# A change to a kernel

A Trainium2 kernel in raw Bass for eight cores. Each change is traced through the code before it is run; then its result is given, and at the end why.

## The inputs

From the reference program:

~~~python
kernel_name = 'mk_sandwich_d2_jaxref_1024_851b07'
~~~

The reference program's inputs, by name, type and shape, before any split over the cores:

~~~text
L0_attn_x: float32 [16, 2048, 1024]
L0_attn_wq_w: float32 [1024, 1024]
L0_attn_wq_b: float32 [1024]
L0_attn_wk_w: float32 [1024, 1024]
L0_attn_wk_b: float32 [1024]
L0_attn_wv_w: float32 [1024, 1024]
L0_attn_wv_b: float32 [1024]
L0_attn_wo_w: float32 [1024, 1024]
L0_attn_wo_b: float32 [1024]
L0_ffn_W_r: float32 [1024, 1024]
L0_ffn_W_k: float32 [1024, 1024]
L0_ffn_W_v: float32 [1024, 1024]
L0_ffn_mu_r: float32 [1024]
L0_ffn_mu_k: float32 [1024]
L1_attn_Wqkv: float32 [3072, 1024]
L1_attn_Wout: float32 [1024, 1024]
L1_ffn_w_gate: int32 [3072, 1024]
L1_ffn_w_up: int32 [3072, 1024]
L1_ffn_w_down: int32 [1024, 3072]
~~~

## The kernel

This version passes the check below. Parts that the changes do not touch are left out, as marked.

~~~python
import numpy as np
import ml_dtypes
from contextlib import ExitStack
import concourse.bass as bass
import concourse.mybir as mybir
from concourse.bass_utils import run_bass_kernel_spmd
F32 = mybir.dt.float32
BF16 = mybir.dt.bfloat16
I32 = mybir.dt.int32
ALU = mybir.AluOpType
AF = mybir.ActivationFunctionType
AX = mybir.AxisListType.X
NCORES = 8
D = 1024
# ... lines 15 to 17 left out
NSTRIPE = TOK // STRIPE
TPS = 4
NCH = D // 128
H = 16
DH = 64
BS = 256
HID = 3072
# ... lines 25 to 30 left out
class Map:
    def __init__(self, nc, offset, end):
        self.nc, self.at, self.end = nc, offset, end
    def __call__(self, name, shape, dtype):
        size = shape[1] * (4 if dtype == F32 else 2)
        t = self.nc.alloc_sbuf_tensor_at(name, shape, dtype, offset=self.at)
        self.at += -(-size // 32) * 32
        assert self.at <= self.end, (name, self.at, self.end)
        return t[:]
# ... lines 40 to 49 left out
        self.s_xn, self.s_tp, self.s_T = new("xn"), new("x_transposed"), new("xnT")
# ... lines 51 to 75 left out
    def wait_ended(self, e, me, k):
        for name in ("pe", "act", "dve", "pool", "sp"):
            if name != me:
                e.wait_ge(self.s_end[name], k)
    def leave(self, e, me):
        e.drain().then_inc(self.s_end[me], 1)
class Ring:
# ... lines 83 to 85 left out
        self.at = {key: i for i, key in enumerate(self.order)}
        self.read = []
    def bank(self, key):
        return self.banks[self.at[key] % len(self.banks)]
    def take(self, e, key, sem, value):
        i, nb = len(self.read), len(self.banks)
        assert self.order[i] == key, (self.order[i], key)
        if i >= nb:
            e.wait_ge(*self.read[i - nb])
        self.read.append((sem, value))
        return self.banks[i % nb]
class Flow:
    def __init__(self, nc, stack, tag, st, cd, x_in, x_out, k, eps_out=EPS):
        self.tag, self.cd, self.k, self.st = tag, cd, k, st
        self.x_in, self.x_out, self.eps_out = x_in, x_out, eps_out
        self.N0 = 4 * NSTRIPE * k
        self.ident = st.ident
        self.sems = Sems(nc, stack, tag)
        self.s_T, self.s_lno, self.s_ap = st.s_T, st.s_lno, st.s_ap
        self.nbo, self.rso = st.nbo, st.rso
        self.next = None
# ... lines 107 to 115 left out
        st, g = self.st, self.N0 + n
# ... lines 117 to 122 left out
    def dve_stats_in(self, e, n):
        st, g = self.st, self.N0 + n
        q, x = g % 4, st.xbuf(g)
        loaded, count = st.xsem(g)
        e.wait_ge(loaded, count)
        for hh in range(2):
            e.bn_stats(st.sti[:, q * 12 + hh * 6:q * 12 + hh * 6 + 6],
                       x[:, hh * 512:hh * 512 + 512])
        if g >= 4:
            e.wait_ge(st.s_lni, g - 3)
        e.drain()
        e.bn_aggr(st.mvi[:, 2 * q:2 * q + 2],
                  st.sti[:, q * 12:q * 12 + 12]).then_inc(st.s_mvi, 1)
    def pool_params(self, e, mv, rs, nb, q, eps):
        st = self.st
        e.tensor_scalar(st.ve, mv[:, 2 * q + 1:2 * q + 2], eps, None,
                        ALU.add).then_inc(st.s_pp, 1)
# ... lines 140 to 147 left out
        st, g = self.st, self.N0 + n
# ... lines 149 to 152 left out
    def act_xn(self, e, n):
        st, g = self.st, self.N0 + n
        q = g % 4
        e.wait_ge(st.s_lni, g + 1)
        if g >= 4:
            e.wait_ge(st.s_tp, g - 3)
        e.activation(st.xn[g % st.NXN], st.xbuf(g), AF.Identity,
                     bias=st.nbi[:, q:q + 1],
                     scale=st.rsi[:, q:q + 1]).then_inc(st.s_xn, 1)
# ... lines 162 to 172 left out
        st, g = self.st, self.N0 + n
        e.wait_ge(st.s_xn, g + 1)
        self.pe_tr(e, bank, st.xn[g % st.NXN]).then_inc(st.s_tp, 1)
    def act_xT(self, e, n, bank):
        st, g = self.st, self.N0 + n
# ... lines 178 to 180 left out
        e.activation(self.x_cols(n),
                     bank.bitcast(BF16).rearrange("p (c w) -> p c w", c=NCH),
                     AF.Copy).then_inc(st.s_T, 1)
    def sp_x_again(self, e, n):
        st, g = self.st, self.N0 + n
# ... lines 186 to 195 left out
        st, g = self.st, self.N0 + n
# ... lines 197 to 203 left out
        st, g = self.st, self.N0 + n
# ... lines 205 to 207 left out
    def dve_add(self, e, n, halves):
        st, g = self.st, self.N0 + n
# ... lines 210 to 214 left out
        for half in range(2):
            h = xt[:, half * 512:half * 512 + 512]
            e.scalar_tensor_tensor(h, halves[half], st.rso[:, q:q + 1], h,
                                   ALU.mult, ALU.add).then_inc(st.s_ap, 1)
    def act_norm(self, e, n):
# ... lines 220 to 222 left out
        e.activation(o, o, AF.Identity, bias=self.nbo[:, q:q + 1],
                     scale=self.rso[:, q:q + 1]).then_inc(self.s_nrm, 1)
    def dve_final(self, e, n):
        st, g = self.st, self.N0 + n
# ... lines 227 to 229 left out
        e.tensor_tensor(xt, xt, self.outb[n % 2], ALU.add).then_inc(st.s_ap, 2)
    def pool_store(self, e, n):
        st, g = self.st, self.N0 + n
# ... lines 233 to 235 left out
    def dve_norm_out(self, e, n):
        g, o = self.N0 + n, self.outb[n % 2]
        q = g % 4
        e.wait_ge(self.s_lno, g + 1)
        e.tensor_scalar(o, o, self.rso[:, q:q + 1], self.nbo[:, q:q + 1],
                        ALU.mult, ALU.add).then_inc(self.s_nrm, 1)
    def pool_final(self, e, n):
        st, g = self.st, self.N0 + n
# ... lines 244 to 246 left out
        e.tensor_tensor(xt, xt, self.outb[n % 2], ALU.add).then_inc(st.s_ap, 2)
# ... lines 248 to 250 left out
    def pool_load(e, sbuf, dram, cols, sem):
        e.dma_start(sbuf, dram.rearrange("(c p) h -> p c h", p=128)[:, :, cols]
                    ).then_inc(sem, 16)
class L0Attn(Flow):
    def __init__(self, nc, stack, sb, ps, st, cd, x_in, x_out, k):
        P = "p1"
# ... lines 257 to 266 left out
        self.xnT = sb(P + "_xnT", [128, NCH * 512], BF16)
# ... lines 268 to 278 left out
        n = self.sems.new
# ... lines 280 to 284 left out
        self.s_smm, self.s_msk = n("scores"), n("masked")
# ... lines 286 to 289 left out
        self.ring = Ring(self.pj, self.order())
# ... lines 291 to 326 left out
    def sp(self, e):
        cd = self.cd
        for t in range(TPS):
            self.sp_x(e, t)
        e.dma_start(self.bk, cd["l0a_bk"]).then_inc(self.s_b[0], 16)
        e.dma_start(self.bq, cd["l0a_bq"]).then_inc(self.s_b[1], 16)
        e.dma_start(self.mask4, cd["l0mask4"]).then_inc(self.s_b[2], 16)
# ... lines 334 to 351 left out
    def pool(self, e):
# ... lines 353 to 359 left out
        e.dma_start(self.bvb, self.cd["l0a_bvb"]).then_inc(self.s_bb[0], 16)
        self.pool_weight(e, 6)
        self.pool_weight(e, 7)
        e.dma_start(self.bob, self.cd["l0a_bob"]).then_inc(self.s_bb[1], 16)
# ... lines 364 to 383 left out
    def pe_feat(self, e, kind, s, co, w, sem, rel):
        bank = self.ring.take(e, (kind, s, co), rel, 8 * s + co + 1)
# ... lines 386 to 389 left out
        ins.then_inc(sem, 1)
# ... lines 391 to 394 left out
        bank = self.ring.take(e, ("kT", n), self.s_ktm, n + 1)
# ... lines 396 to 402 left out
        bank = self.ring.take(e, ("v", s, k), self.s_vf, 8 * s + k + 1)
# ... lines 404 to 408 left out
    def pe_scores(self, e, n):
# ... lines 410 to 413 left out
        for half in range(2):
            banks = [self.ring.take(e, ("s", n, q), self.s_msk, 4 * n + q + 1)
                     for q in (2 * half, 2 * half + 1)]
            for p in range(4 * half, 4 * half + 4):
                for hi in range(2):
# ... lines 419 to 424 left out
                    if p % 4 == 3:
                        ins.then_inc(self.s_smm, 1)
# ... lines 427 to 485 left out
    def pe(self, e):
        for t in range(TPS):
            self.pe_x(e, t)
        for s in range(NSTRIPE):
            n = 4 * s
            e.wait_ge(self.s_T, self.N0 + n + 4)
# ... lines 492 to 595 left out
    def dve_v(self, e, s, k):
# ... lines 597 to 600 left out
        e.tensor_tensor(self.vst[:, t * D + eh * 512:t * D + eh * 512 + 512],
                        self.ring.bank(("v", s, k)),
                        self.bvb[:, eh * 512:eh * 512 + 512],
                        ALU.add).then_inc(self.s_vf, 1)
    def dve_mask(self, e, n):
        for q in range(4):
            e.wait_ge(self.s_smm, 4 * n + q + 1)
            if n == 0 and q == 0:
                e.wait_ge(self.s_b[2], 16)
            e.tensor_tensor(self.sT[n % 2][:, q * 512:(q + 1) * 512],
                            self.ring.bank(("s", n, q)),
                            self.mask4, ALU.mult).then_inc(self.s_msk, 1)
    def dve_w(self, e, n):
# ... lines 614 to 617 left out
        for eh in range(2):
            h = slice(eh * 512, eh * 512 + 512)
            e.wait_ge(self.s_wmm, 2 * n + eh + 1)
            e.tensor_tensor(o[:, h], self.ring.bank(("w", n, eh)),
                            self.bob[:, h], ALU.add).then_inc(self.s_wf, 1)
# ... lines 623 to 626 left out
    def pe_psum_read(self, e):
        e.wait_ge(self.s_wf, 8 * NSTRIPE)
        e.wait_ge(self.s_T, self.N0 + 4 * NSTRIPE + 4)
# ... lines 630 to 660 left out
class L0Ffn(Flow):
    W, OFF = 528, 16
    def __init__(self, nc, stack, sb, ps, st, cd, x_in, x_out, k):
        P = "p2"
# ... lines 665 to 670 left out
        self.xnT = [sb(P + f"_xnT{i}", [128, NCH * self.W], BF16) for i in range(2)]
# ... lines 672 to 679 left out
        n = self.sems.new
        self.ring = Ring(self.pj, self.order())
# ... lines 682 to 719 left out
    def sp(self, e):
        self.st.wait_ended(e, "sp", self.k)
        e.dma_start(self.mur, self.cd["l0f_mur"]).then_inc(self.s_mu[0], 16)
        e.dma_start(self.muk, self.cd["l0f_muk"]).then_inc(self.s_mu[1], 16)
# ... lines 724 to 778 left out
    def pe_psum_read(self, e):
        e.wait_ge(self.s_T, self.N0 + 4 * NSTRIPE + 4)
# ... lines 781 to 799 left out
        bank = self.ring.take(e, ("k", s, co), self.s_krel, 8 * s + co + 1)
# ... lines 801 to 869 left out
    def act(self, e):
        self.st.wait_ended(e, "act", self.k)
        for s in range(NSTRIPE):
# ... lines 873 to 895 left out
            for t in range(1, TPS):
# ... lines 897 to 908 left out
                if more and t == 1:
                    self.act_xn(e, n + 11)
# ... lines 911 to 916 left out
    def dve_carry(self, e, u):
# ... lines 918 to 925 left out
        else:
            e.wait_ge(self.s_T, self.N0 + 4 * u)
# ... lines 928 to 930 left out
    def dve_d(self, e, u, c0, c1):
        if c0 == 0:
            e.wait_ge(self.s_T, self.N0 + 4 * u + 4)
# ... lines 934 to 937 left out
        e.tensor_tensor(
            self.dT.rearrange("p (c w) -> p c w", c=NCH)[:, c0:c1, :],
            x[:, c0:c1, self.OFF:self.OFF + 512],
            x[:, c0:c1, self.OFF - 1:self.OFF + 511],
            ALU.subtract).then_inc(self.s_d, c1 - c0)
    def dve_mix_r(self, e, u, c0, c1):
        x = self.x3(u)
        e.wait_ge(self.s_d, 8 * u + c1)
        if u >= 2:
            e.wait_ge(self.s_rmm, 8 * (u - 1))
        for c in range(c0, c1):
            e.scalar_tensor_tensor(
# ... lines 950 to 952 left out
                ALU.mult, ALU.add).then_inc(self.s_xr, 1)
    def dve_mix_k(self, e, u, c0, c1):
# ... lines 955 to 957 left out
        for c in range(c0, c1):
            e.scalar_tensor_tensor(
# ... lines 960 to 962 left out
                ALU.mult, ALU.add).then_inc(self.s_xk, 1)
    def dve_out(self, e, n):
        s, t = n // 4, n % 4
        o = self.outb[n % 2]
        if n >= 2:
            e.wait_ge(self.s_ap, 2 * (self.N0 + n) - 2)
        for eh in range(2):
            h = slice(eh * 512, eh * 512 + 512)
            e.wait_ge(self.s_vmm, 2 * n + eh + 1)
            e.wait_ge(self.s_rs, 2 * n + eh + 1)
            e.tensor_tensor(o[:, h], self.ring.bank(("v", n, eh)),
                            self.rsig[n % 2][:, h], ALU.mult).then_inc(self.s_out, 1)
# ... lines 975 to 978 left out
    def dve(self, e):
# ... lines 980 to 984 left out
        self.dve_stats_in(e, 4)
        e.wait_ge(self.s_mu[1], 16)
        self.dve_mix_k(e, 0, 0, NCH)
        self.dve_stats_in(e, 5)
        self.dve_carry(e, 1)
        self.dve_stats_in(e, 6)
        self.dve_stats_in(e, 7)
        for s in range(NSTRIPE):
            nxt, more, n = s + 1 < NSTRIPE, s + 2 <= NSTRIPE, 4 * s
            if more:
                self.dve_stats_in(e, n + 8)
# ... lines 996 to 998 left out
            if more:
                self.dve_stats_in(e, n + 9)
# ... lines 1001 to 1004 left out
            if more:
                self.dve_stats_in(e, n + 10)
                self.dve_stats_in(e, n + 11)
# ... lines 1008 to 1011 left out
class L1Attn(Flow):
    def __init__(self, nc, stack, sb, ps, st, cd, x_in, x_out, k):
# ... lines 1014 to 1020 stand in the diff
        super().__init__(nc, stack, P, st, cd, x_in, x_out, k)
# ... lines 1022 to 1029 stand in the diff
        self.otm = [sb(P + f"_otm{i}", [128, 2 * D], BF16) for i in range(2)]
        self.ofm = [sb(P + f"_ofm{i}", [128, D], BF16) for i in range(2)]
        self.outb = [sb(P + f"_out{i}", [128, D], F32) for i in range(2)]
# ... lines 1033 to 1038 left out
        n = self.sems.new
# ... lines 1040 to 1042 left out
        self.s_mm, self.s_ev = n("dense_mm"), n("dense_evicted")
        self.s_sw = [n("swapped0"), n("swapped1")]
        self.s_rot = n("rotated")
        self.s_smm, self.s_max, self.s_exp = n("scores"), n("max"), n("exp")
# ... lines 1047 to 1052 stand in the diff
    def dense_start(s):
        return 0 if s < 0 else 24 if s == 0 else 52 + 32 * (s - 1)
# ... lines 1055 to 1058 left out
    def g_v(self, u, t, eh):
        k = 2 * t + eh
        if u == 0:
            return 16 + k
        return self.dense_start(u - 1) + 16 + (4 if u >= 2 else 0) + k + (
            4 if k >= 4 else 0)
# ... lines 1065 to 1075 left out
    def order(self):
        for co in range(NCH):
            yield "d", self.g_q(0, co)
        for co in range(NCH):
            yield "d", self.g_k(0, co)
            if co % 2 == 1:
                yield "x", 4 + co // 2
        for k in range(8):
            yield "d", self.g_v(0, k // 2, k % 2)
        for s in range(NSTRIPE):
# ... lines 1086 to 1093 stand in the diff
    @staticmethod
    def slot_tr(s, j):
        if j in (5, 7, 9, 13) and s + 2 <= NSTRIPE:
            return [("x", 4 * s + 8 + (5, 7, 9, 13).index(j))]
        if j in (2, 3) and s >= 1:
            return [("o", s - 1, j)]
# ... lines 1100 to 1105 stand in the diff
        if j in (12, 13):
            return [self.g_w(s, j - 12, eh) for eh in range(2)]
# ... lines 1108 to 1114 left out
        return [self.g_v(s + 1, t, eh) for eh in range(2)]
    def own_cols(self, n):
        t = n % 4
        return self.xnT[(n // 4) % 2].rearrange("p (c w) -> p c w", c=NCH)[
            :, :, t * 128:t * 128 + 128]
    def act_wait_xnT(self, e, u):
        if u >= 2:
            e.wait_ge(self.s_mm, self.g_v(u - 2, 3, 1) + 1)
    def sp_swap(self, e, u, r):
# ... lines 1124 to 1126 left out
        if i >= 2:
            e.wait_ge(self.s_rot, i - 1)
# ... lines 1129 to 1132 left out
    def sp(self, e):
        self.st.wait_ended(e, "sp", self.k)
        e.dma_start(self.cmask, self.cd["l1cmask"]).then_inc(self.s_tab[2], 16)
# ... lines 1136 to 1163 left out
    def pool_weight(self, e, i):
        w, d, j = ((self.wqkv, "l1a_wqkvT", i) if i < 6 else
                   (self.wout, "l1a_woutT", i - 6))
        cols = slice(j * 512, j * 512 + 512)
        self.pool_load(e, w.rearrange("p (c h) -> p c h", c=NCH)[:, :, cols],
                       self.cd[d], cols, self.s_w[i])
    def pool_tables(self, e):
        e.dma_start(self.cosT, self.cd["l1cos"]).then_inc(self.s_tab[0], 16)
        e.dma_start(self.ssT, self.cd["l1sin"]).then_inc(self.s_tab[1], 16)
# ... lines 1173 to 1175 left out
    def pool(self, e):
        for n in range(4, 8):
            self.pool_params_in(e, n)
        self.st.wait_ended(e, "pool", self.k)
        self.pool_weight(e, 6)
# ... lines 1181 to 1186 stand in the diff
                self.pool_params_in(e, n)
            if s >= 1:
# ... lines 1189 to 1192 left out
            if s >= 1:
                self.pool_params_out(e, 4 * s - 2)
                self.pool_params_out(e, 4 * s - 1)
                self.pool_out(e, 4 * s - 2)
# ... lines 1197 to 1209 stand in the diff
    def pe_bank(self, e, g):
        return self.ring.take(e, ("d", g), self.s_ev, g + 1)
    def pe_x(self, e, n):
        self.pe_xT(e, n, self.ring.take(e, ("x", n), self.s_T, self.N0 + n + 1))
    def pe_o(self, e, s, t):
        b = t // 2
        bank = self.ring.take(e, ("o", s, t), self.s_ofm, 4 * s + t + 1)
# ... lines 1217 to 1219 left out
    def pe_qk(self, e, u, co, woff, g):
        if u == 0 and co % 4 == 0:
            e.wait_ge(self.s_w[(woff + co * 128) // 512], 16)
        bank = self.pe_bank(e, g)
        for c in range(NCH):
            o = c * self.W3 + woff + co * 128
            ins = e.matmul(bank, self.wqkv[:, o:o + 128],
                           self.xnT[u % 2][:, c * 512:(c + 1) * 512],
                           start=(c == 0), stop=(c == NCH - 1))
        ins.then_inc(self.s_mm, 1)
    def pe_v(self, e, u, t, eh):
        if u == 0 and t == 0:
            e.wait_ge(self.s_w[4 + eh], 16)
        bank = self.pe_bank(e, self.g_v(u, t, eh))
        for c in range(NCH):
            o = c * self.W3 + 2 * D + eh * 512
            ins = e.matmul(bank,
                           self.xnT[u % 2][:, c * 512 + t * 128:c * 512 + t * 128 + 128],
                           self.wqkv[:, o:o + 512],
                           start=(c == 0), stop=(c == NCH - 1))
        ins.then_inc(self.s_mm, 1)
    def pe_w(self, e, s, t, eh):
# ... lines 1242 to 1245 left out
        bank = self.pe_bank(e, self.g_w(s, t, eh))
        for c in range(NCH):
            ins = e.matmul(bank, self.ofm[t % 2][:, c * 128:(c + 1) * 128],
                           self.wout[:, c * D + eh * 512:c * D + eh * 512 + 512],
                           start=(c == 0), stop=(c == NCH - 1))
        ins.then_inc(self.s_mm, 1)
    def pe_scores(self, e, i):
        s, j = i // 16, i % 16
        b, p = j // 8, j % 8
        if j == 0:
            e.wait_ge(self.s_rot, 4 * s + 4)
# ... lines 1257 to 1261 left out
        for hi in range(2):
            r = slice(64 * hi, 64 * hi + 64)
            q, k = self.qrot[s % 2][r, :], self.krot[s % 2][r, :]
# ... lines 1265 to 1267 left out
        for hi in range(2):
            r = slice(64 * hi, 64 * hi + 64)
            q, k = self.qrot[s % 2][r, :], self.krot[s % 2][r, :]
# ... lines 1271 to 1273 left out
        for hi in range(2):
            for c0 in (0, 256):
                ins = e.matmul(
                    self.psc[:, hi * 512 + c0:hi * 512 + c0 + 128], self.ident,
                    self.cmask, start=False, stop=(c0 == 256))
        ins.then_inc(self.s_smm, 1)
# ... lines 1280 to 1288 left out
    def pe_values(self, e, i):
# ... lines 1290 to 1292 left out
        if p == 0:
            e.wait_ge(self.s_ev, self.g_v(s, 2 * b + 1, 1) + 1)
# ... lines 1295 to 1299 left out
        for hi in range(2):
# ... lines 1301 to 1306 left out
            out = self.po[:, 130 + hi * 65:130 + hi * 65 + 65]
            e.matmul(out, pt[:, o + 128:o + 256], v[0], start=True, stop=False)
# ... lines 1309 to 1315 stand in the diff
    def pe(self, e):
        self.prev.pe_psum_read(e)
        e.wait_ge(self.s_T, self.N0 + 4)
# ... lines 1319 to 1327 left out
        for s in range(NSTRIPE):
            nxt = s + 1 < NSTRIPE
            for j in range(16):
# ... lines 1331 to 1341 left out
                if j < 4 and nxt:
                    if j == 0:
                        e.wait_ge(self.s_T, self.N0 + 4 * s + 8)
# ... lines 1345 to 1356 left out
                    for eh in range(2):
                        self.pe_w(e, s, j - 12, eh)
# ... lines 1359 to 1370 stand in the diff
    def act_raw(self, e, u, r, co, g):
        i = 4 * u + r
        e.wait_ge(self.s_mm, g + 1)
        if i >= 2 and co % 4 == 0:
            e.wait_ge(self.s_rot, i - 1)
        e.activation(self.raw[i % 2][:, (co % 4) * 512:(co % 4) * 512 + 512],
                     self.ring.bank(("d", g)), AF.Copy,
                     scale=DH ** -0.5 if r < 2 else 1.0).then_inc(self.s_ev, 1)
    def act_v(self, e, u, t, eh):
        g = self.g_v(u, t, eh)
        e.wait_ge(self.s_mm, g + 1)
        if u >= 2 and eh == 0:
            e.wait_ge(self.s_omm, 16 * (u - 1))
        e.activation(
            self.v1[u % 2].rearrange("p (t h c) -> p t h c", t=TPS, h=H)
            [:, t, 8 * eh:8 * eh + 8, 0:64],
            self.ring.bank(("d", g)).rearrange("p (h c) -> p h c", c=64),
            AF.Copy).then_inc(self.s_ev, 1)
    def act_w(self, e, s, t, eh):
        g, n = self.g_w(s, t, eh), 4 * s + t
        e.wait_ge(self.s_mm, g + 1)
        if n >= 2 and eh == 0:
            e.wait_ge(self.s_ap, 2 * (self.N0 + n) - 2)
        e.activation(self.outb[n % 2][:, eh * 512:eh * 512 + 512],
                     self.ring.bank(("d", g)), AF.Copy).then_inc(self.s_ev, 1)
# ... lines 1396 to 1400 left out
    def act_exp(self, e, i):
# ... lines 1402 to 1405 left out
        for hi in range(2):
            for qt, (c0, c1) in enumerate(((0, 128), (128, 384))):
                ins = e.activation(
                    self.prob[i % 2][:, hi * 384 + c0:hi * 384 + c1],
# ... lines 1410 to 1415 stand in the diff
            self.act_raw(e, 0, co // 4, co, self.g_q(0, co))
            if co % 2 == 1:
                self.act_xn(e, 4 + co // 2)
        for co in range(NCH):
            self.act_raw(e, 0, 2 + co // 4, co, self.g_k(0, co))
            if co % 2 == 1:
                self.act_xT(e, 4 + co // 2, self.ring.bank(("x", 4 + co // 2)))
# ... lines 1423 to 1425 left out
        for s in range(NSTRIPE):
            nxt = s + 1 < NSTRIPE
            for j in range(16):
# ... lines 1429 to 1432 left out
                if j in (3, 5, 7, 12) and s + 2 <= NSTRIPE:
                    self.act_xn(e, 4 * s + 8 + (3, 5, 7, 12).index(j))
                for key in self.slot_tr(s, j):
                    if key[0] == "x":
                        self.act_xT(e, key[1], self.ring.bank(key))
# ... lines 1438 to 1450 left out
                    for eh in range(2):
                        self.act_w(e, s, j - 12, eh)
# ... lines 1453 to 1459 stand in the diff
    def rope_parts(self, u, r):
        i, off = 4 * u + r, (u % (NSTRIPE // 2)) * 512
        dst = (self.qrot if r < 2 else self.krot)[u % 2][
# ... lines 1463 to 1468 left out
        return i, dst, raw, swp, cos, sin
    def dve_rope_cos(self, e, u, r):
        i, dst, raw, swp, cos, sin = self.rope_parts(u, r)
# ... lines 1472 to 1476 left out
        if u >= 2:
            e.wait_ge(self.s_smm, 16 * (u - 1))
        e.tensor_tensor(dst, raw, cos, ALU.mult)
    def dve_rope_sin(self, e, u, r):
        i, dst, raw, swp, cos, sin = self.rope_parts(u, r)
        e.wait_ge(self.s_sw[i % 2], 64 * (i // 2 + 1))
        e.tensor_tensor(swp, swp, sin, ALU.mult)
        e.drain()
        e.tensor_tensor(dst, dst, swp, ALU.add).then_inc(self.s_rot, 1)
    def dve_max(self, e, i):
        e.wait_ge(self.s_smm, i + 1)
# ... lines 1488 to 1495 left out
    def dve_norm(self, e, i):
# ... lines 1497 to 1506 left out
        e.tensor_tensor(
# ... lines 1508 to 1510 left out
            ALU.mult).then_inc(self.s_on, 1)
    def dve_ofm(self, e, s, t):
        e.wait_ge(self.s_otp, 4 * s + t + 1)
        if t >= 2:
            e.wait_ge(self.s_mm, self.g_w(s, t - 2, 1) + 1)
        elif s >= 1:
            e.wait_ge(self.s_mm, self.g_w(s - 1, t + 2, 1) + 1)
        e.tensor_copy(self.ofm[t % 2],
                      self.ring.bank(("o", s, t)).bitcast(BF16)).then_inc(
                          self.s_ofm, 1)
    def dve_stats(self, e, n):
        s, t = n // 4, n % 4
        for eh in range(2):
# ... lines 1524 to 1529 stand in the diff
        self.st.wait_ended(e, "dve", self.k)
        for i in range(2):
# ... lines 1532 to 1537 left out
        for s in range(NSTRIPE):
            nxt, more, prv = s + 1 < NSTRIPE, s + 2 <= NSTRIPE, s >= 1
            n = 4 * s + 8
            for j in range(16):
                i = 16 * s + j
                self.dve_max(e, i)
                if i >= 2:
                    self.dve_norm(e, i - 2)
# ... lines 1546 to 1551 stand in the diff
                    self.dve_stats(e, 4 * s - {0: 3, 7: 2, 8: 1}[j])
                if j == 1 and prv:
                    self.dve_norm_out(e, 4 * s - 3)
                if j == 9 and prv:
                    self.dve_norm_out(e, 4 * s - 1)
                if j in (2, 5, 9, 11) and nxt:
                    self.dve_rope_cos(e, s + 1, (2, 5, 9, 11).index(j))
                if j in (4, 6, 12, 13) and nxt:
                    self.dve_rope_sin(e, s + 1, (4, 6, 12, 13).index(j))
                if j in (1, 3, 5, 10) and more:
                    self.dve_stats_in(e, n + (1, 3, 5, 10).index(j))
                if j == 14:
# ... lines 1564 to 1590 stand in the diff
        self.pd = [ps(P + f"_pd{i}", [128, 512], F32) for i in range(3)]
# ... lines 1592 to 1599 stand in the diff
        return self.xnT.rearrange("p (c w) -> p c w", c=NCH)[
            :, :, t * 128:t * 128 + 128]
    def act_wait_xnT(self, e, u):
        e.wait_ge(self.s_umm, 24 * u)
    def sp(self, e):
        for s in range(NSTRIPE):
            if s + 1 < NSTRIPE:
                for t in range(TPS):
# ... lines 1608 to 1626 stand in the diff
            if s + 1 < NSTRIPE:
                for t in range(TPS):
                    self.pool_params_in(e, 4 * s + 4 + t)
            for t in range(TPS):
                self.pool_params_out(e, 4 * s + t)
                self.pool_store(e, 4 * s + t)
# ... lines 1633 to 1656 stand in the diff
                e.wait_ge(self.s_umm, i + 1)
                e.wait_ge(self.s_sil, i + 1)
# ... lines 1659 to 1666 stand in the diff
                for eh in range(2):
                    e.wait_ge(self.s_dmm, 2 * n + eh + 1)
                    self.dve_stats_out(e, n, eh, banks[eh])
                self.dve_aggr_out(e, n)
                self.dve_add(e, n, banks)
    def pe_x(self, e, n):
# ... lines 1673 to 1698 stand in the diff
                        self.pe_x(e, 4 * s + 4 + t)
                    g = 8 * s + 2 * t + eh
                    if g >= 3:
                        e.wait_ge(self.s_ap, 2 * self.N0 + g - 2)
                    for hc in range(self.NHC):
                        if t == 0 and eh == 0:
                            e.wait_ge(self.s_ha, 24 * s + hc + 1)
                            if s == 0 and hc % 6 == 0:
                                e.wait_ge(self.s_wd[hc // 6], 16)
                        ins = e.matmul(
                            self.pd[g % 3],
                            self.hact[hc][:, t * 128:t * 128 + 128],
                            self.wd[hc // 6][:, (hc % 6) * D + eh * 512:
                                             (hc % 6) * D + eh * 512 + 512],
                            start=(hc == 0), stop=(hc == self.NHC - 1))
                    ins.then_inc(self.s_dmm, 1)
SB0, ARENA, SB1 = 16512, 16512 + 26112, 229344
W2 = ARENA
P1_AT = ARENA + 49216
W3 = SB1 - 57344
P2_AT = ARENA + 49216
class Placer:
    def __init__(self, nc, offset, end, own):
        self.row = Map(nc, offset, end)
        self.own = own
    def __call__(self, name, shape, dtype):
        for prefix, at in self.own:
            if name.startswith(prefix):
                return at(name, shape, dtype)
        return self.row(name, shape, dtype)
def _host_prep(inputs):
# ... lines 1730 to 1768 left out
    shared["l1f_wgT"] = T(np.asarray(inputs["L1_ffn_w_gate"]))
    shared["l1f_wuT"] = T(np.asarray(inputs["L1_ffn_w_up"]))
    shared["l1f_wdT"] = T(np.asarray(inputs["L1_ffn_w_down"]))
# ... lines 1772 to 1787 left out
W_SHAPES = {
# ... lines 1789 to 1795 left out
    "l1f_wgT": ([D, HID], I32), "l1f_wuT": ([D, HID], I32),
    "l1f_wdT": ([HID, D], I32),
# ... lines 1798 to 1802 left out
def build_program():
    nc = bass.Bass("TRN2", target_bir_lowering=False)
    stack = ExitStack()
    cd = {}
# ... lines 1807 to 1812 stand in the diff
    xs = [x_first] + [nc.dram_tensor(f"xmid{k}", [TOK, D], F32,
                                     kind="Internal").ap()
                      for k in range(3)] + [y_last]
    xnt1 = Map(nc, P1_AT, P1_AT + 8448)
    xnt2 = Map(nc, P1_AT, P1_AT + 8448)
    xnt2b = Map(nc, P1_AT + 8448, P1_AT + 16896)
    xnt3 = Map(nc, P1_AT, P1_AT + 8448)
# ... lines 1820 to 1826 stand in the diff
        Placer(nc, P1_AT + 8448, SB1, [("p1_xnT", xnt1)]),
        Placer(nc, P2_AT + 16896, W3,
               [("p2_xnT0", xnt2), ("p2_xnT1", xnt2b), ("p2_w", w2), ("p2_mu", w2)]),
# ... lines 1830 to 1839 stand in the diff
        with ExitStack() as own:
            def ps(n, shape, dt, own=own):
                return own.enter_context(nc.psum_tensor(n, shape, dt))[:]
            passes.append(cls(nc, stack, places[k], ps, st, cd, xs[k], xs[k + 1], k))
    for a, b in zip(passes, passes[1:]):
        a.next, b.prev = b, a
    with nc.Block() as blk:
# ... lines 1847 to 1868 left out
        def _(e):
            e.dma_start(st.ident, cd["ident"]).then_inc(st.s_ident, 16)
# ... lines 1871 to 1875 left out
def kernel(**inputs):
# ... lines 1877 to 1881 left out
    for c in range(NCORES):
        m = {n: shared[n] for n in W_SHAPES}
        m["x_in"] = x[c]
        in_maps.append(m)
# ... lines 1886 to 1888 left out
~~~

## The check

Each version is built for the chip and then run in the instruction-level simulator with its race detector on. The run must end, and the outputs must be finite and agree with the reference within bounds. A version can fail by a data race, a semaphore race, a deadlock, NaN or inf, wrong values, a read of memory that it has not written, or a refusal by the build. The simulator fills memory that was never written with NaN and refuses most reads of bytes that still belong to an earlier tile.

## Change 1, to the kernel above

~~~diff
--- before.py
+++ after.py
@@ -1014,7 +1014,6 @@
         P = "p3"
         self.W3 = 3 * D
         self.wqkv = sb(P + "_wqkv", [128, NCH * self.W3], BF16)
-        self.wout = sb(P + "_wout", [128, NCH * D], BF16)
         self.cosT = sb(P + "_cos", [128, SEQLEN], BF16)
         self.ssT = sb(P + "_ss", [128, SEQLEN], BF16)
         self.cmask = sb(P + "_cmask", [128, 128], BF16)
@@ -1022,8 +1021,11 @@
         self.xnT = [sb(P + f"_xnT{i}", [128, NCH * 512], BF16) for i in range(2)]
         self.raw = [sb(P + f"_raw{i}", [128, 2048], BF16) for i in range(2)]
         self.swp = [sb(P + f"_swp{i}", [128, 2048], BF16) for i in range(2)]
-        self.qrot = [sb(P + f"_qrot{i}", [128, NCH * 512], BF16) for i in range(2)]
-        self.krot = [sb(P + f"_krot{i}", [128, NCH * 512], BF16) for i in range(2)]
+        self.qrot, self.krot = [], []
+        for i in range(2):
+            self.qrot.append(sb(P + f"_qrot{i}", [128, NCH * 512], BF16))
+            self.krot.append(sb(P + f"_krot{i}", [128, NCH * 512], BF16))
+        self.wout = sb(P + "_wout", [128, NCH * D], BF16)
         self.v1 = [sb(P + f"_v{i}", [128, TPS * H * 65], BF16) for i in range(2)]
         self.prob = [sb(P + f"_prob{i}", [128, 768], BF16) for i in range(2)]
         self.probT = [sb(P + f"_probT{i}", [128, 768], BF16) for i in range(2)]
@@ -1047,6 +1049,7 @@
         self.s_pt, self.s_pte = n("probT"), n("probT_evicted")
         self.s_omm, self.s_on = n("values"), n("normed")
         self.s_nrm = n("out_normed")
+        self.s_th, self.s_cv = n("tanh"), n("weights_converted")
         self.s_otp, self.s_ofm = n("o_transposed"), n("ofm")
         self.ring = Ring(self.pj, self.order())
     @staticmethod
@@ -1086,8 +1089,12 @@
             for j in range(16):
                 yield from self.slot_tr(s, j)
                 yield from (("d", g) for g in self.slot_dense(s, j))
+                for hc in self.slot_fill(s, j):
+                    yield from (("g", hc), ("u", hc))
+        yield from (("g", 9), ("u", 9), ("g", 10), ("u", 10))
         for t in (2, 3):
             yield "o", NSTRIPE - 1, t
+        yield from (("g", 11), ("u", 11))
         for t in (2, 3):
             for eh in range(2):
                 yield "d", self.g_w(NSTRIPE - 1, t, eh)
@@ -1100,6 +1107,11 @@
         if j in (10, 11):
             return [("o", s, j - 10)]
         return []
+    @staticmethod
+    def slot_fill(s, j):
+        if s + 1 < NSTRIPE or j not in (3, 6, 7, 8, 9, 10, 11, 14, 15):
+            return []
+        return [(3, 6, 7, 8, 9, 10, 11, 14, 15).index(j)]
     def slot_dense(self, s, j):
         if j in (4, 5):
             return [self.g_w(s - 1, j - 2, eh) for eh in range(2)] if s >= 1 else []
@@ -1181,6 +1193,13 @@
         self.pool_weight(e, 7)
         for s in range(NSTRIPE):
             n, more = 4 * s + 8, s + 2 <= NSTRIPE
+            if s == NSTRIPE - 1:
+                e.wait_ge(self.s_cv, 16 * 12)
+                e.wait_ge(self.s_mm, self.g_v(s, 3, 1) + 1)
+                e.wait_ge(self.s_rot, 4 * NSTRIPE)
+                for i in range(3):
+                    self.next.pool_w_in(e, i)
+                self.next.pool_w_gate(e, 3)
             if s >= 1:
                 self.pool_params_out(e, 4 * s - 3)
             if more:
@@ -1197,13 +1216,13 @@
                 self.pool_out(e, 4 * s - 1)
             if more:
                 self.pool_params_in(e, n + 3)
-            if s == NSTRIPE - 1:
-                e.wait_ge(self.s_mm, self.g_v(s, 3, 1) + 1)
-                e.wait_ge(self.s_rot, 4 * NSTRIPE)
-                for b in range(2):
-                    self.next.pool_w_in(e, b)
+            if s < 6:
+                for i in (2 * s, 2 * s + 1):
+                    self.next.pool_convert(e, i, self.s_cv)
             self.pool_params_out(e, 4 * s)
             self.pool_out(e, 4 * s)
+        e.wait_ge(self.s_smm, 16 * NSTRIPE)
+        self.next.pool_w_up(e, 3)
         for n in range(4 * NSTRIPE - 3, 4 * NSTRIPE):
             self.pool_params_out(e, n)
             self.pool_out(e, n)
@@ -1309,7 +1328,12 @@
             ins = e.matmul(out, pt[:, o + 256:o + 384], v[1], start=False,
                            stop=True)
         ins.then_inc(self.s_omm, 1)
+    def pe_fill(self, e, hc):
+        nx = self.next
+        nx.pe_gate(e, 0, hc, self.ring.take(e, ("g", hc), nx.s_sil, hc + 1))
+        nx.pe_up(e, 0, hc, self.ring.take(e, ("u", hc), nx.s_ha, hc + 1))
     def pe_psum_read(self, e):
+        e.wait_ge(self.next.s_ha, 12)
         e.wait_ge(self.s_ev, self.g_w(NSTRIPE - 1, 3, 1) + 1)
         e.wait_ge(self.s_T, self.N0 + 4 * NSTRIPE + 4)
         e.wait_ge(self.s_on, 16 * NSTRIPE)
@@ -1359,12 +1383,17 @@
                 elif j >= 14 and nxt:
                     for eh in range(2):
                         self.pe_v(e, s + 1, j - 12, eh)
+                for hc in self.slot_fill(s, j):
+                    self.pe_fill(e, hc)
         n = 16 * NSTRIPE
         self.pe_values(e, n - 2)
         self.pe_probT(e, n - 1)
+        self.pe_fill(e, 9)
         self.pe_values(e, n - 1)
+        self.pe_fill(e, 10)
         for t in (2, 3):
             self.pe_o(e, NSTRIPE - 1, t)
+        self.pe_fill(e, 11)
         for t in (2, 3):
             for eh in range(2):
                 self.pe_w(e, NSTRIPE - 1, t, eh)
@@ -1410,6 +1439,13 @@
                     self.psc[:, hi * 512 + c0:hi * 512 + c1], AF.Exp,
                     bias=self.nmx[:, m + 2 * qt + hi:m + 2 * qt + hi + 1])
         ins.then_inc(self.s_exp, 1)
+    def act_fill(self, e, hc):
+        nx = self.next
+        e.wait_ge(nx.s_gmm, hc + 1)
+        if hc >= 2:
+            e.wait_ge(nx.s_ha, hc - 1)
+        e.activation(nx.silu[hc % 2], self.ring.bank(("g", hc)), AF.Tanh,
+                     scale=0.5 / 127.0).then_inc(self.s_th, 1)
     def act(self, e):
         self.st.wait_ended(e, "act", self.k)
         for co in range(NCH):
@@ -1453,7 +1489,11 @@
                 elif j >= 14 and nxt:
                     for eh in range(2):
                         self.act_v(e, s + 1, j - 12, eh)
+                for hc in self.slot_fill(s, j):
+                    self.act_fill(e, hc)
         self.act_probT(e, 16 * NSTRIPE - 1)
+        for hc in range(9, 12):
+            self.act_fill(e, hc)
         for t in (2, 3):
             for eh in range(2):
                 self.act_w(e, NSTRIPE - 1, t, eh)
@@ -1524,6 +1564,17 @@
             e.wait_ge(self.s_ev, self.g_w(s, t, eh) + 1)
             self.dve_stats_out(e, n, eh, self.outb[n % 2][:, eh * 512:eh * 512 + 512])
         self.dve_aggr_out(e, n)
+    def dve_fill(self, e, hc):
+        nx = self.next
+        sl = nx.silu[hc % 2]
+        e.wait_ge(self.s_th, hc + 1)
+        e.scalar_tensor_tensor(sl, sl, 1.0, self.ring.bank(("g", hc)),
+                               ALU.add, ALU.mult).then_inc(nx.s_sil, 1)
+        e.wait_ge(nx.s_sil, hc + 1)
+        e.wait_ge(nx.s_umm, hc + 1)
+        e.scalar_tensor_tensor(nx.hact[hc], sl, 0.5 / 127.0,
+                               self.ring.bank(("u", hc)),
+                               ALU.mult, ALU.mult).then_inc(nx.s_ha, 1)
     def dve(self, e):
         for n in range(4, 8):
             self.dve_stats_in(e, n)
@@ -1546,6 +1597,8 @@
                 for key in self.slot_tr(s, j):
                     if key[0] == "o":
                         self.dve_ofm(e, key[1], key[2])
+                for hc in self.slot_fill(s, j - 1):
+                    self.dve_fill(e, hc)
                 if j in (0, 7, 8) and prv:
                     if j == 8:
                         self.dve_norm_out(e, 4 * s - 2)
@@ -1564,27 +1617,33 @@
                     self.dve_stats(e, 4 * s)
                 if j == 15:
                     self.dve_norm_out(e, 4 * s)
+        self.dve_fill(e, 8)
         self.dve_norm(e, 16 * NSTRIPE - 2)
+        self.dve_stats(e, 4 * NSTRIPE - 3)
+        self.dve_fill(e, 9)
         self.dve_norm(e, 16 * NSTRIPE - 1)
+        self.dve_norm_out(e, 4 * NSTRIPE - 3)
+        self.dve_fill(e, 10)
         for t in (2, 3):
             self.dve_ofm(e, NSTRIPE - 1, t)
-        for n in range(4 * NSTRIPE - 3, 4 * NSTRIPE):
+        self.dve_fill(e, 11)
+        for n in range(4 * NSTRIPE - 2, 4 * NSTRIPE):
             self.dve_stats(e, n)
             self.dve_norm_out(e, n)
 class L1Ffn(Flow):
     def __init__(self, nc, stack, sb, ps, st, cd, x_in, x_out, k):
         P = "p4"
         self.NHC = HID // 128
-        self.wg = [sb(P + f"_wg{i}", [128, NCH * 768], BF16) for i in range(4)]
-        self.wu = [sb(P + f"_wu{i}", [128, NCH * 768], BF16) for i in range(4)]
+        self.wg, self.wu = [], []
+        for i in range(4):
+            self.wg.append(sb(P + f"_wg{i}", [128, NCH * 768], BF16))
+            self.wu.append(sb(P + f"_wu{i}", [128, NCH * 768], BF16))
         self.wd = [sb(P + f"_wd{i}", [128, 6 * D], BF16) for i in range(4)]
         super().__init__(nc, stack, P, st, cd, x_in, x_out, k,
                          eps_out=EPS * 127.0 ** 4)
         self.xnT = sb(P + "_xnT", [128, NCH * 512], BF16)
-        first = sb(P + "_hfirst", [128, 4 * 512], BF16)
-        rest = sb(P + "_hrest", [128, (self.NHC - 4) * 512], BF16)
-        self.hact = [first[:, c * 512:(c + 1) * 512] for c in range(4)] + [
-            rest[:, c * 512:(c + 1) * 512] for c in range(self.NHC - 4)]
+        hact = sb(P + "_hact", [128, self.NHC * 512], BF16)
+        self.hact = [hact[:, c * 512:(c + 1) * 512] for c in range(self.NHC)]
         self.silu = [sb(P + f"_sl{i}", [128, 512], F32) for i in range(2)]
         self.pg = [ps(P + f"_pg{i}", [128, 512], F32) for i in range(4)]
         self.ptr = ps(P + "_ptr", [128, 512], F32)
@@ -1592,8 +1651,8 @@
         n = self.sems.new
         self.s_gmm, self.s_umm, self.s_dmm = n("gmm"), n("umm"), n("dmm")
         self.s_sil, self.s_ha = n("silu"), n("hact")
-        self.s_wg = [n(f"wg{i}") for i in range(4)]
-        self.s_wu = [n(f"wu{i}") for i in range(4)]
+        self.s_wg = [n(f"wg{i}") for i in range(5)]
+        self.s_wu = [n(f"wu{i}") for i in range(5)]
         self.s_wd = [n(f"wd{i}") for i in range(4)]
     def own_cols(self, n):
         t = n % TPS
@@ -1608,19 +1667,34 @@
                     self.sp_x(e, 4 * s + 4 + t)
             for t in range(TPS):
                 self.sp_x_again(e, 4 * s + t)
-    def pool_w_in(self, e, b):
-        for w, d, sem in ((self.wg[b], "l1f_wgT", self.s_wg[b]),
-                          (self.wu[b], "l1f_wuT", self.s_wu[b])):
-            self.pool_load(e, w.rearrange("p (c h) -> p c h", c=NCH),
-                           self.cd[d], slice(b * 768, b * 768 + 768), sem)
+    PIECES = ((0, 384), (384, 768), (768, 1536), (1536, 2304), (2304, 3072))
+    FIRST = 12
+    def pool_convert(self, e, i, sem):
+        w, b = i // 4, i % 4
+        q = ((slice(None), slice(b * 768, b * 768 + 768)) if w < 2 else
+             (slice(b * 768, b * 768 + 768), slice(None)))
+        src = self.cd[("l1f_wgT", "l1f_wuT", "l1f_wdT")[w]]
+        dst = self.cd[("wg16", "wu16", "wd16")[w]]
+        e.dma_start(dst[q], src[q]).then_inc(sem, 16)
+    def pool_w_piece(self, e, i, ws, dram, sems):
+        c0, c1 = self.PIECES[i]
+        b = c0 // 768
+        self.pool_load(e, ws[b].rearrange("p (c h) -> p c h", c=NCH)[
+            :, :, c0 - b * 768:c1 - b * 768], self.cd[dram], slice(c0, c1), sems[i])
+    def pool_w_gate(self, e, i):
+        self.pool_w_piece(e, i, self.wg, "wg16", self.s_wg)
+    def pool_w_up(self, e, i):
+        self.pool_w_piece(e, i, self.wu, "wu16", self.s_wu)
+    def pool_w_in(self, e, i):
+        self.pool_w_gate(e, i)
+        self.pool_w_up(e, i)
     def pool_w_out(self, e, b):
         self.pool_load(e, self.wd[b].rearrange("p (c d) -> p c d", c=6),
-                       self.cd["l1f_wdT"][b * 768:b * 768 + 768, :],
+                       self.cd["wd16"][b * 768:b * 768 + 768, :],
                        slice(0, D), self.s_wd[b])
     def pool(self, e):
         self.st.wait_ended(e, "pool", self.k)
-        for b in range(2, 4):
-            self.pool_w_in(e, b)
+        self.pool_w_in(e, 4)
         for b in range(4):
             self.pool_w_out(e, b)
         for s in range(NSTRIPE):
@@ -1633,24 +1707,23 @@
         for r in range(2):
             e.wait_ge(self.st.s_st[r], 16 * 8 * NSTRIPE)
     def act(self, e):
-        self.st.wait_ended(e, "act", self.k)
-        for s in range(NSTRIPE):
-            for hc in range(self.NHC):
+        for s in range(NSTRIPE):
+            for hc in range(0 if s else self.FIRST, self.NHC):
                 i = 24 * s + hc
                 e.wait_ge(self.s_gmm, i + 1)
                 if i >= 2:
                     e.wait_ge(self.s_ha, i - 1)
                 e.activation(self.silu[hc % 2], self.pg[(2 * hc) % 4], AF.Silu,
                              scale=1.0 / 127.0).then_inc(self.s_sil, 1)
-                if s + 1 < NSTRIPE and hc in (7, 11, 15, 19):
-                    self.act_xn(e, 4 * s + 4 + (hc - 7) // 4)
+                at = (7, 11, 15, 19) if s else (13, 15, 18, 21)
+                if s + 1 < NSTRIPE and hc in at:
+                    self.act_xn(e, 4 * s + 4 + at.index(hc))
             if s + 1 < NSTRIPE:
                 for t in range(TPS):
                     self.act_xT(e, 4 * s + 4 + t, self.ptr)
     def dve(self, e):
-        self.st.wait_ended(e, "dve", self.k)
-        for s in range(NSTRIPE):
-            for hc in range(self.NHC):
+        for s in range(NSTRIPE):
+            for hc in range(0 if s else self.FIRST, self.NHC):
                 i = 24 * s + hc
                 if s >= 1 and hc == 0:
                     e.wait_ge(self.s_dmm, 8 * s)
@@ -1659,8 +1732,9 @@
                 e.tensor_tensor(self.hact[hc],
                                 self.pg[(2 * hc + 1) % 4],
                                 self.silu[hc % 2], ALU.mult).then_inc(self.s_ha, 1)
-                if s + 1 < NSTRIPE and hc in (4, 8, 12, 16):
-                    self.dve_stats_in(e, 4 * s + 4 + (hc - 4) // 4)
+                at = (4, 8, 12, 16) if s else (12, 14, 16, 19)
+                if s + 1 < NSTRIPE and hc in at:
+                    self.dve_stats_in(e, 4 * s + 4 + at.index(hc))
             for t in range(TPS):
                 n = 4 * s + t
                 banks = [self.pd[(2 * n + eh) % 3] for eh in range(2)]
@@ -1673,26 +1747,32 @@
         if n >= 5:
             e.wait_ge(self.s_T, self.N0 + n)
         self.pe_xT(e, n, self.ptr)
+    def pe_half(self, e, hc, w, sem, bank):
+        for c in range(NCH):
+            o = c * 768 + (hc % 6) * 128
+            ins = e.matmul(bank, w[hc // 6][:, o:o + 128],
+                           self.xnT[:, c * 512:(c + 1) * 512],
+                           start=(c == 0), stop=(c == NCH - 1))
+        ins.then_inc(sem, 1)
+    def pe_gate(self, e, s, hc, bank):
+        if hc == 0:
+            e.wait_ge(self.s_T, self.N0 + 4 * s + 4)
+        if s == 0 and hc in (0, 3, 6, 12, 18):
+            e.wait_ge(self.s_wg[(0, 3, 6, 12, 18).index(hc)], 16)
+        self.pe_half(e, hc, self.wg, self.s_gmm, bank)
+    def pe_up(self, e, s, hc, bank):
+        if s == 0 and hc in (0, 3, 6, 12, 18):
+            e.wait_ge(self.s_wu[(0, 3, 6, 12, 18).index(hc)], 16)
+        self.pe_half(e, hc, self.wu, self.s_umm, bank)
     def pe(self, e):
         self.prev.pe_psum_read(e)
         for s in range(NSTRIPE):
-            e.wait_ge(self.s_T, self.N0 + 4 * s + 4)
-            for hc in range(self.NHC):
+            for hc in range(0 if s else self.FIRST, self.NHC):
                 i = 24 * s + hc
-                if s == 0 and hc % 6 == 0:
-                    e.wait_ge(self.s_wg[hc // 6], 16)
-                    e.wait_ge(self.s_wu[hc // 6], 16)
-                for w, sem, rel, bank in (
-                        (self.wg, self.s_gmm, self.s_sil, self.pg[(2 * hc) % 4]),
-                        (self.wu, self.s_umm, self.s_ha, self.pg[(2 * hc + 1) % 4])):
-                    if i >= 2:
-                        e.wait_ge(rel, i - 1)
-                    for c in range(NCH):
-                        o = c * 768 + (hc % 6) * 128
-                        ins = e.matmul(bank, w[hc // 6][:, o:o + 128],
-                                       self.xnT[:, c * 512:(c + 1) * 512],
-                                       start=(c == 0), stop=(c == NCH - 1))
-                    ins.then_inc(sem, 1)
+                e.wait_ge(self.s_sil, i - 1)
+                self.pe_gate(e, s, hc, self.pg[(2 * hc) % 4])
+                e.wait_ge(self.s_ha, i - 1)
+                self.pe_up(e, s, hc, self.pg[(2 * hc + 1) % 4])
             for t in range(TPS):
                 for eh in range(2):
                     if s + 1 < NSTRIPE and eh == t // 3:
@@ -1807,6 +1887,8 @@
     for name in sorted(W_SHAPES):
         shp, dt = W_SHAPES[name]
         cd[name] = nc.dram_tensor(name, shp, dt, kind="ExternalInput").ap()
+    for name, shp in (("wg16", [D, HID]), ("wu16", [D, HID]), ("wd16", [HID, D])):
+        cd[name] = nc.dram_tensor(name, shp, BF16, kind="Internal").ap()
     st = Stream(nc, stack, Map(nc, SB0, ARENA))
     x_first = nc.dram_tensor("x_in", [TOK, D], F32, kind="ExternalInput").ap()
     y_last = nc.dram_tensor("y", [TOK, D], F32, kind="ExternalOutput").ap()
@@ -1820,7 +1902,8 @@
     xnt4 = Map(nc, P1_AT, P1_AT + 8448)
     w2 = Map(nc, W2, W2 + 49216)
     w3 = Map(nc, W3, SB1)
-    w4a = Map(nc, W3, SB1)
+    w4a = Map(nc, W3 + 8192, SB1)
+    hact = Map(nc, P1_AT + 8704, P1_AT + 33280)
     w4 = Map(nc, ARENA, P1_AT)
     w4b = Map(nc, ARENA, P1_AT)
     places = [
@@ -1830,10 +1913,10 @@
         Placer(nc, P1_AT + 8448, W3,
                [("p3_xnT0", xnt3), ("p3_wqkv", w3), ("p3_cos", w3), ("p3_ss", w3),
                 ("p3_wout", w4), ("p3_qrot", w4), ("p3_krot", w4)]),
-        Placer(nc, P1_AT + 8448, W3,
-               [("p4_xnT", xnt4), ("p4_wg0", w4a), ("p4_wu0", w4a),
-                ("p4_wg1", w4a), ("p4_wu1", w4a), ("p4_hfirst", w4a),
-                ("p4_sl", w4a), ("p4_wg", w4b), ("p4_wu", w4b)]),
+        Placer(nc, P1_AT + 33280, W3 + 8192,
+               [("p4_xnT", xnt4), ("p4_hact", hact), ("p4_wg0", w4a),
+                ("p4_wu0", w4a), ("p4_wg1", w4a), ("p4_wu1", w4a),
+                ("p4_wg", w4b), ("p4_wu", w4b)]),
     ]
     passes = []
     for k, cls in enumerate((L0Attn, L0Ffn, L1Attn, L1Ffn)):
~~~

### Trace

1. Hunks in order.
- P3 SBUF: `wout` now follows `qrot0, krot0, qrot1, krot1`. New semaphores are `s_th` and `s_cv`.
- Ring order and `slot_fill`: nine gate/up pairs in the last P3 stripe, three more after it.
- Pool P3: conversions, earlier weight loads, a late `pool_w_up(e, 3)`.
- PE, ACT and DVE of P3: `pe_fill`, `act_fill`, `dve_fill`; the DVE tail is reordered.
- P4: allocation order, one `hact`, five weight semaphores, BF16 DRAM copies, `FIRST = 12`. `wait_ended` is removed from `act` and `dve`.
- - DRAM tensors `wg16`, `wu16`, `wd16`; `w4a` starts at `W3 + 8192`; new map `hact`.

2. Addresses. ARENA is 42624, P1_AT 91840, W3 172000, SB1 229344. The w3 map is 57344 bytes: wqkv takes 49152, which leaves 8192 for the two tables, consistent with SEQLEN 2048, four stripes and NSTRIPE 8.
- P3 w4: qrot0 42624, krot0 50816, qrot1 59008, krot1 67200, wout 75392 to 91776. The end is 91840, so it fits.
- P4 w4a starts at 180192 with four tiles of 12288 and ends at 229344, exactly SB1. Allocation order wg0, wu0, wg1, wu1 matches.
- P4 w4b: wg2 42624, wu2 54912, wg3 67200, wu3 79488 to 91776. It fits.
- P4 hact: 100544 + 24576 = 125120, exactly its end.
- P4 row: wd 125120 to 174272, silu to 178368, limit 180192. No refusal for space.

3. What does hact lie over? P3's row starts at 100288: cmask 256 bytes, then xnT1 100544, raw0 108736, raw1 112832, swp0 116928, swp1 121024, ending at 125120. So hact[0..7] covers xnT1 and hact[8..11] covers raw0. Is stripe 7's xnT1 still read? Its readers are the q, k and v matmuls of u=7, the last being `self.pe_v(e, s + 1, j - 12, eh)` at s=6, j=15. `dve_fill` waits `nx.s_umm`, incremented by later PE matmuls, and MATMULs complete in program order. For raw0, the swap DMA read is covered by `e.wait_ge(self.s_sw[i % 2], 64 * (i // 2 + 1))` on the same DVE queue, one stripe earlier. Both overlaps are ordered.

4. Silu at 174272 to 178368 lies inside wqkv. `act_fill` first waits `nx.s_gmm`, which PE raises only after every wqkv matmul. P4's xnT shares xnT0's bytes; it is filled for n=32..35 during s=6, after u=6 was consumed, and `pe_gate` at hc=0 waits `self.N0 + 4 * s + 4`.

5. Early weight loads at s=7. `e.wait_ge(self.s_mm, self.g_v(s, 3, 1) + 1)` and `s_rot` at 32 retire wqkv, cos and ss, so pieces 0 to 2 may land. wg2 covers qrot0 and half of krot0: does any score still read them? Stripe 7 reads index 1. Stripe 6's scores end with i=111; that call site is left out, but the tail (`pe_values(n - 2)`, `pe_probT(n - 1)`) points to scores running ahead of them, before the v matmuls at j=15. wu2 covers krot0's rest and qrot1; `self.s_smm` at 128 closes that. wg3 and wu3 cover krot1 and wout and are loaded after `wait_ended`, as is wd over v1 and the other P3 buffers.

6. DRAM copies. Conversions run at s=0..5, two each, i=0..11, each adding 16. The wait `16 * 12` asks for the full total, so a partial count of one DMA cannot satisfy it. The Trainium skill says a casting DMA must come from GpSimd; `pool_convert` is on Pool. All readers of the copies follow on Pool. The split 0..3, 4..7, 8..11 covers wg, wu and wd.

7. Weight semaphores. Pieces begin at hc 0, 3, 6, 12, 18, matching the index tuple. Fills need pieces 0 to 2; P4 starts at 12 with piece 3, then 18 with piece 4. All five are loaded for both gate and up.

8. Values. ACT gives tanh(g/254); DVE gives (tanh+1)·g and then times 0.5/127 times u, equal to silu(g/127)·u. Each DVE instruction has one PSUM input, as the Trainium skill requires, and the fp32 in-place write meets equal addresses. The second DVE instruction waits `nx.s_sil` at hc+1, so the same-engine read is guarded. ACT reuse of a silu slot waits `nx.s_ha` at hc-1, two fills back.

9. Can two engines' increments of `s_sil` mix? DVE makes 1 to 12, ACT 13 onward. ACT at i=12 waits `s_gmm` 13, and PE reaches that matmul only after `e.wait_ge(self.next.s_ha, 12)`. DVE's twelve are then complete. `s_ap` passes from Pool to DVE likewise: P4's first add needs `s_dmm`, hence wd, which Pool issues after its P3 end.

10. Ring and deadlock. The number of `pj` banks is left out; psc takes two, and four is taken here. In slot 3 come o(6,3), g0, u0; slot 5's first w waits g0's release, given by DVE at j=4. Slot 8's g3 waits g1, released at DVE j=7. Slot 10: u5 waits g4; DVE at j=10 first does `dve_ofm(7,0)`, whose transpose PE issued ahead of g5. Slot 11 has the same form.
Tail: g10 waits g8, the first DVE tail item. o2 waits g9, and before `dve_fill(9)` stand only norm 126 and stats 29. g11 waits g10, which DVE handles before the ofm pair; w(3,0) waits g11, handled after it. PE's tail matches the ring's order key by key.

11. Pool as a link in a cycle: it waits for all scores before params 29. The scores need DVE and ACT up to slot 15; DVE's norm_out 28 uses params 28, already issued. DVE norm_out 29 stands before fill 10, and Pool reaches params 29 once scores 127 and norm_out 28 are done. No cycle.

12. Removed waits in P4 `act` and `dve`. ACT touches silu and st.xn, guarded by `s_gmm`, `s_ha`, `s_tp`. DVE touches hact[12..23] over raw0's end, raw1 and swp, which rope finished with in stripe 6. PSUM: pg, ptr and pd are written only after `pe_psum_read`, which includes fills, evictions and norms. Counts hold: `s_umm` reaches 12 + 12 = 24 before stripe 1's `act_wait_xnT`.

13. Weighing. No fault was found. The riskiest access is wg2's early load over qrot0 and krot0, closed by the `s_mm` wait on `g_v(s, 3, 1) + 1` given PE order. Residual doubt sits in the left-out loop bodies, the bank count and the semaphore total. The forecast is a pass.

Verdict before the run: it passes the check (chance of passing: 82 in 100).

### Result

The version passed the check. It also gave the right result on a Trainium2 chip.

## Why change 1 passed

A near version deadlocked:

~~~text
DeadlockException: Deadlock detected!
simulate(): machine quiescent with 5 timeline(s) still parked — deadlock:
  Core 0: ACT waits for DVE, DVE waits for SP, SP waits for ACT.
  Core 0: ACT is stuck at I-22987 (EventSemaphore, just before kernel.py:1716): p4_hact (Sem206) is 13 and must be >= 14. DVE I-27493 (TensorTensor, kernel.py:1731) would add 1, but comes 8 instructions after I-27485, where DVE is stuck; 178 more instructions would add to it.
[cut]
~~~

From that version to this one:

~~~diff
--- before.py
+++ after.py
@@ -1716,6 +1716,7 @@
                 e.activation(self.silu[hc % 2], self.pg[(2 * hc) % 4], AF.Silu,
                              scale=1.0 / 127.0).then_inc(self.s_sil, 1)
-                if s + 1 < NSTRIPE and hc in (7, 11, 15, 19):
-                    self.act_xn(e, 4 * s + 4 + (hc - 7) // 4)
+                at = (7, 11, 15, 19) if s else (13, 15, 18, 21)
+                if s + 1 < NSTRIPE and hc in at:
+                    self.act_xn(e, 4 * s + 4 + at.index(hc))
             if s + 1 < NSTRIPE:
                 for t in range(TPS):
@@ -1732,6 +1733,7 @@
                                 self.pg[(2 * hc + 1) % 4],
                                 self.silu[hc % 2], ALU.mult).then_inc(self.s_ha, 1)
-                if s + 1 < NSTRIPE and hc in (4, 8, 12, 16):
-                    self.dve_stats_in(e, 4 * s + 4 + (hc - 4) // 4)
+                at = (4, 8, 12, 16) if s else (12, 14, 16, 19)
+                if s + 1 < NSTRIPE and hc in at:
+                    self.dve_stats_in(e, 4 * s + 4 + at.index(hc))
             for t in range(TPS):
                 n = 4 * s + t
~~~

The easiest place to break is the schedule of the next stripe's input tiles. `FIRST = 12` makes stripe 0 of `L1Ffn` begin at hc 12, so old trigger points below 12 never come up. The earlier passing kernel ran hc from 0, so hc 4, 7, 8 and 11 were reached.

In the near version DVE kept `(4, 8, 12, 16)` and ACT `(7, 11, 15, 19)`. On stripe 0 only 12, 16 and 15, 19 fire: the statistics and `act_xn` of n = 4 and 5 are dropped. After hc 12 (hact 13) DVE goes straight to `dve_stats_in(e, 6)`. Counting back 8 instructions from the hc 13 `tensor_tensor` reaches `e.wait_ge(loaded, count)`, which fits "DVE waits for SP". ACT at hc 15 needs hact 14. SP waits for ACT, likely for a buffer freed by a skipped `act_xn`; the body of `sp_x` is left out.

Here `(12, 14, 16, 19) if s == 0`, in effect, and `(13, 15, 18, 21)` give all four tiles a point. Statistics of n = 4 follow DVE hc 12 and `act_xn(4)` follows ACT hc 13; n = 5 follows at 14 and 15, before n = 6 at 16. The rule is from the code: each per-tile step must still be issued, in order, after the loop start moves.

The trace in hindsight. The forecast was right, but the place the near version shows was never examined: no step mentions the `at` tuples, and step 11's "No cycle" covers only Pool in P3. The forecast rested on steps 2 to 12, mainly the overlaps and the ring order.

Step 12 is false in "hact[12..23] over raw0's end, raw1 and swp": 100544 + 12 · 1024 = 112832, the start of raw1, so raw0 ends under hact[11].

Step 10 guessed four `pj` banks, and steps 5, 10 and 11 leaned on left-out loop bodies. The pass settles, for the simulator, the doubts about bank count and semaphore total; the chip gave the right result in its run.

To carry over. When a loop's start index is raised, check every `hc in (...)` trigger inside it on each engine: points below the new start vanish, and a later tile may then wait on a step that was never issued.
